# A change to a kernel

A Trainium2 kernel in raw Bass. Each change is traced through the code before it is run; then its result is given, and at the end why.

## The inputs

From the reference program:

~~~python
kernel_name = 'mk_gnn_ffn_d4_gnn_r16_d9afd5'
~~~

The reference program's inputs, by name, type and shape:

~~~text
x: float32 [625, 512]
src: int32 [20000]
dst: int32 [20000]
edge_type_32: int32 [20000]
edge_weight: float32 [20000]
edge_weight1: float32 [20000, 1]
L0_gnn_weight: float32 [8, 512, 512]
L0_gnn_bias: float32 [512]
L0_ffn_Wg: float32 [512, 16]
L0_ffn_bg: float32 [16]
L0_ffn_We: float32 [16, 512, 512]
L0_ffn_be: float32 [16, 512]
L1_gnn_W_conv: float32 [512, 128]
L1_gnn_b_conv: float32 [128]
L1_gnn_W_lin: float32 [128, 512]
L1_gnn_b_lin: float32 [512]
L1_ffn_gate_weight: float32 [1, 512, 8]
L1_ffn_experts: float32 [8, 512, 512]
L2_gnn_bases: float32 [8, 512, 512]
L2_gnn_w_comp: float32 [32, 8]
L2_gnn_h_bias: float32 [512]
L2_ffn_W_ih: float32 [4, 2048, 512]
L2_ffn_W_hh: float32 [4, 2048, 512]
L2_ffn_b_ih: float32 [4, 2048]
L2_ffn_b_hh: float32 [4, 2048]
L2_ffn_W_sel: float32 [4, 1536]
L2_ffn_b_sel: float32 [4]
L3_gnn_W1: float32 [512, 1024]
L3_gnn_att_src1: float32 [4, 256]
L3_gnn_att_dst1: float32 [4, 256]
L3_gnn_b1: float32 [1024]
L3_gnn_W2: float32 [1024, 1024]
L3_gnn_att_src2: float32 [4, 256]
L3_gnn_att_dst2: float32 [4, 256]
L3_gnn_b2: float32 [1024]
L3_gnn_fcW: float32 [1024, 512]
L3_gnn_fcb: float32 [512]
L3_ffn_r_w1: float32 [512, 128]
L3_ffn_r_b1: float32 [128]
L3_ffn_r_w2: float32 [128, 3]
L3_ffn_r_b2: float32 [3]
L3_ffn_wq0: float32 [512, 512]
L3_ffn_wk0: float32 [512, 512]
L3_ffn_wv0: float32 [512, 512]
L3_ffn_wo0: float32 [512, 512]
L3_ffn_wq1: float32 [512, 512]
L3_ffn_wk1: float32 [512, 256]
L3_ffn_wv1: float32 [512, 256]
L3_ffn_wo1: float32 [512, 512]
L3_ffn_wq2: float32 [512, 512]
L3_ffn_wk2: float32 [512, 64]
L3_ffn_wv2: float32 [512, 64]
L3_ffn_wo2: float32 [512, 512]
~~~

## The kernel

This version passes the check below. Parts that the changes do not touch are left out, as marked.

~~~python
from contextlib import ExitStack
import concourse.bass as bass
from concourse import mybir
from concourse.alu_op_type import AluOpType as ALU
F32 = mybir.dt.float32
F16 = mybir.dt.float16
BF16 = mybir.dt.bfloat16
U32 = mybir.dt.uint32
I32 = mybir.dt.int32
ACT = mybir.ActivationFunctionType
X_AXIS = mybir.AxisListType.X
RMAX = bass.bass_isa.ReduceOp.absmax
N = 625
D = 512
R = 125
NT = N // R
KC = D // 128
E = 20000
# ... lines 19 to 25 stand in the diff
def allocate(nc, ctx, I):
    B = Buffers()
    B.I = I
    def sb(name, shape, dt):
        return ctx.enter_context(nc.sbuf_tensor(name, shape, dt))
    def sem(name):
        return ctx.enter_context(nc.semaphore(name))
    B.x = sb("x", [R, NT, D], F32)
    B.xn_full = sb("xn", [128, NT * D], F32)
    B.xn = B.xn_full[0:R, :].rearrange("p (j d) -> p j d", j=NT)
    B.xnT = sb("xnT", [128, KC * N], F32)
    B.ident = sb("ident", [128, 128], F32)
    B.iota_h = sb("iota_h", [R, N], F16)
    B.iota_f = sb("iota_f", [R, N], F32)
    B.ones = sb("ones", [128, 128], F32)
    B.zero = sb("zero", [128, 512], BF16)
    B.srci = sb("srci", [R, ET], I32)
    B.w = sb("w", [R, ET], F32)
    B.srcf = sb("srcf", [R, ET], F32)
    B.dstf = sb("dstf", [R, ET], F32)
    B.cnt = sb("cnt", [R, NT, N], F32)
    B.wdeg = sb("wdeg", [R, NT], F32)
    B.stats = sb("ln_stats_sb", [R, NT, 6], F32)
    B.mv = sb("ln_mv", [R, NT, 2], F32)
    B.var = sb("ln_var_sb", [R, NT], F32)
    B.root = sb("ln_root", [R, NT], F32)
    B.rstd = sb("ln_rstd_sb", [R, NT], F32)
    B.bank = [ctx.enter_context(nc.psum_tensor(f"bank{i}", [128, 512], F32)) for i in range(8)]
    B.ln_stats, B.ln_aggr, B.ln_rstd, B.ln_norm, B.ln_turn, B.ln_xnT, B.ln_var, B.ln_sqrt = [
        sem(n) for n in ("ln_stats", "ln_aggr", "ln_rstd", "ln_norm", "ln_turn", "ln_xnT", "ln_var", "ln_sqrt")]
    B.ln_calls = 0
    return B
def load_constants(nc, B):
    I = B.I
    with ExitStack() as ctx:
        loaded = ctx.enter_context(nc.semaphore("const_loaded"))
# ... lines 62 to 123 left out
def count_edges(nc, ctx, B):
    I = B.I
    def sb(name, shape, dt):
        return here.enter_context(nc.sbuf_tensor(name, shape, dt))
    def sem(name):
        return nc.alloc_semaphore(name)
    (loaded, cast, wsplit, hot_ready, hot_used, wcols, done) = [
        sem("cnt_" + n) for n in "loaded cast wsplit hot_ready hot_used wcols done".split()]
    evac = sem("cnt_evac")
    S = N + 3
    TAIL = S - 512
    with ExitStack() as here:
# ... lines 136 to 180 left out
        def _(pe):
            for i in range(7):
                nc.tensor.matmul(B.bank[i][0:R, :], B.zero[0:R, 0:R], B.zero[0:R, :], start=True, stop=False)
            def add(k, b):
# ... lines 185 to 196 left out
def chebyshev(nc, ctx, B):
    I = B.I
    K = I["L0_gnn_weight"].shape[0]
    def sb(name, shape, dt):
        return here.enter_context(nc.sbuf_tensor(name, shape, dt))
    def sem(name):
        return nc.alloc_semaphore(name)
# ... lines 204 to 207 left out
    w_loaded = (w_loaded0, w_loaded1)
    xnT = B.xnT[:].rearrange("p (c n) -> p c n", c=KC)
    with ExitStack() as here:
        wk = sb("cheb_w", [128, 2, KC, D], F32)
        bias = sb("cheb_bias", [1, D], F32)
# ... lines 213 to 323 left out
def route_expert(nc, ctx, B):
    I = B.I
    EX = I["L0_ffn_Wg"].shape[1]
    def sb(name, shape, dt):
        return here.enter_context(nc.sbuf_tensor(name, shape, dt))
    def sem(name):
        return nc.alloc_semaphore(name)
# ... lines 331 to 334 left out
    xnT = B.xnT[:].rearrange("p (c n) -> p c n", c=KC)
    with ExitStack() as here:
# ... lines 337 to 345 left out
        score = sb("route_score", [1, EX], F32)
        total_e = sb("route_total_e", [1, 1], F32)
        inv = sb("route_inv", [1, 1], F32)
        best = sb("route_best", [1, 8], F32)
        pick = sb("route_pick", [1, 8], U32)
        gate = sb("route_gate", [1, 1], F32)
        gates = sb("route_gates", [R, 1], F32)
# ... lines 353 to 411 left out
SLOTS = 16
LOT = 4
AHEAD = 2
def gcn(nc, ctx, B):
    I = B.I
    H = I["L1_gnn_W_conv"].shape[1]
    def sb(name, shape, dt):
        return here.enter_context(nc.sbuf_tensor(name, shape, dt))
    def sem(name):
        return nc.alloc_semaphore(name)
    (loaded, deg_step, root_done, rsqrt_step, h_done, h_scaled, h_stored, idx_kept, hot_ready,
     hot_used, agg_done, agg_kept, bias_ready, bias_done, out_done) = [sem("gcn_" + n) for n in (
         "loaded deg_step root_done rsqrt_step h_done h_scaled h_stored idx_kept hot_ready "
         "hot_used agg_done agg_kept bias_ready bias_done out_done").split()]
# ... lines 426 to 428 left out
    xnT = B.xnT[:].rearrange("p (c n) -> p c n", c=KC)
    with ExitStack() as here:
# ... lines 431 to 442 left out
        rows = sb("gcn_rows", [R, SLOTS, H], F32)
# ... lines 444 to 467 left out
        def _(dve):
# ... lines 469 to 489 left out
            with dve.Fori(0, ET // SLOTS) as g:
                for i in range(SLOTS):
                    k = g * SLOTS + i
                    dve.wait_ge(hot_used, k + 1)
                    if i % LOT == 0:
                        at = (i + AHEAD * LOT) % SLOTS
# ... lines 496 to 550 left out
def choose_experts(nc, ctx, B):
    I = B.I
    EX = I["L1_ffn_experts"].shape[0]
    ROUNDS = -(-(N // EX) // 8)
    SPARE = 8 * ROUNDS - N // EX
    def sb(name, shape, dt):
        return here.enter_context(nc.sbuf_tensor(name, shape, dt))
    def sem(name):
        return nc.alloc_semaphore(name)
# ... lines 560 to 563 left out
    w_loaded = (w_loaded0, w_loaded1)
    xnT = B.xnT[:].rearrange("p (c n) -> p c n", c=KC)
    with ExitStack() as here:
        wg = sb("choose_wg", [128, KC, EX], F32)
        we = sb("choose_we", [128, 2, KC, D], F32)
        gates = sb("choose_gates", [R, NT, EX], F32)
# ... lines 570 to 577 left out
        order = sb("choose_order", [R, NT, EX], F32)
# ... lines 579 to 687 left out
def relational(nc, ctx, B):
    with nc.sbuf_tensor("rel_largest", [128, L2_BASES + 2], F32) as largest:
        B.largest = largest
        relational_rows(nc, ctx, B)
        relational_sum(nc, ctx, B)
def relational_rows(nc, ctx, B):
    I = B.I
# ... lines 695 to 699 left out
    def sb(name, shape, dt):
        return here.enter_context(nc.sbuf_tensor(name, shape, dt))
    def sem(name):
        return nc.alloc_semaphore(name)
# ... lines 704 to 707 left out
    w_loaded = (w_loaded0, w_loaded1)
# ... lines 709 to 711 left out
    B.rel_h = nc.dram_tensor("rel_h", (N * NR, D), F32, kind="Internal").ap()
    xnT = B.xnT[:].rearrange("p (c n) -> p c n", c=KC)
# ... lines 714 to 834 left out
BUFS = 4
def relational_sum(nc, ctx, B):
    I = B.I
    NR = I["c_w_compT"].shape[1]
    NB = L2_BASES
    def sb(name, shape, dt):
        return here.enter_context(nc.sbuf_tensor(name, shape, dt))
    def sem(name):
        return nc.alloc_semaphore(name)
    (loaded, idx_step, max_step, max_all, scale_step, norm_ready, hi_ready, lo_ready, hot_ready, used, bias_done,
     done) = [sem("sum_" + n) for n in (
         "loaded idx_step max_step max_all scale_step norm_ready hi_ready lo_ready hot_ready used bias_done "
         "done").split()]
    gathered = [sem(f"sum_gathered{i}") for i in range(SLOTS)]
    idx_ready = [sem(f"sum_idx_ready{i}") for i in range(SLOTS // LOT)]
    with ExitStack() as here:
        et = sb("sum_et", [R, ET], I32)
        norm = sb("sum_norm", [R, ET], F32)
        bias = sb("sum_bias", [1, D], F32)
# ... lines 854 to 856 left out
        rows = sb("sum_rows", [R, SLOTS, D], F32)
        parts = sb("sum_parts", [R, BUFS, 2, D], F16)
# ... lines 859 to 865 left out
        scale, inv = bits[0:R, 0:1].bitcast(F32), bits[0:R, 1:2].bitcast(F32)
# ... lines 867 to 886 left out
        def _(dve):
# ... lines 888 to 923 left out
            with dve.Fori(0, ET // SLOTS) as g:
                for i in range(SLOTS):
                    k = dve.snap(g * SLOTS + i)
                    dve.wait_ge(used, k + 1)
                    if i % LOT == 0:
                        at = (i + AHEAD * LOT) % SLOTS
                        nc.vector.tensor_copy(idx[:, at:at + LOT], idx_all[:, bass.ds(k + AHEAD * LOT, LOT)]
                                              ).then_inc(idx_ready[at // LOT], 1)
                    nc.vector.tensor_scalar(hot[:, i % BUFS, :], B.iota_h[:], B.dstf[:, bass.ds(k, 1)], None,
                                            ALU.is_equal).then_inc(hot_ready, 1)
                    dve.wait_ge(hi_ready, k + 1)
                    nc.vector.scalar_tensor_tensor(out=parts[:, i % BUFS, 1, :], in0=rows[:, i, :],
                                                   scalar=norm[:, bass.ds(k, 1)], in1=parts[:, i % BUFS, 0, :],
                                                   op0=ALU.mult, op1=ALU.subtract).then_inc(lo_ready, 1)
            dve.wait_ge(bias_done, 1)
            for m in range(NT):
                nc.vector.tensor_tensor(B.x[:, m, :], B.x[:, m, :], B.bank[NT][0:R, :], ALU.add
                                        ).then_inc(scale_step, 1)
            for m in range(NT):
                dve.wait_ge(scale_step, 8 + m)
                dve.wait_ge(done, m + 1)
                nc.vector.scalar_tensor_tensor(out=B.x[:, m, :], in0=B.bank[m][0:R, :], scalar=inv, in1=B.x[:, m, :],
                                               op0=ALU.mult, op1=ALU.add)
        @block.scalar
        def _(act):
            act.wait_ge(norm_ready, 1)
            with act.Fori(0, ET // SLOTS) as g:
                for i in range(SLOTS):
# ... lines 952 to 957 left out
                    nc.scalar.activation(parts[:, i % BUFS, 0, :], rows[:, i, :], ACT.Copy,
                                         scale=norm[:, bass.ds(k, 1)]).then_inc(hi_ready, 1)
        @block.tensor
        def _(pe):
            pe.wait_ge(loaded, 48)
            nc.tensor.matmul(B.bank[NT][0:R, :], B.ones[0:1, 0:R], bias[:], start=True, stop=True
# ... lines 964 to 967 left out
            with pe.Fori(0, ET // SLOTS) as g:
                for i in range(SLOTS):
                    pe.wait_ge(lo_ready, g * SLOTS + i + 1)
                    pe.wait_ge(hot_ready, g * SLOTS + i + 1)
                    for m in range(NT):
                        for a in range(2):
                            last = nc.tensor.matmul(B.bank[m][0:R, :], hot[:, i % BUFS, m * R:(m + 1) * R],
                                                    parts[:, i % BUFS, a, :], start=False, stop=False)
                    last.then_inc(used, 1)
            for m in range(NT):
                nc.tensor.matmul(B.bank[m][0:R, :], B.zero[0:R, 0:R], B.zero[0:R, :], start=False, stop=True
                                 ).then_inc(done, 1)
# ... lines 980 to 1080 stand in the diff
                                            stop=(c == KC - 1))
            last.then_inc(lx_done, 1)
BLOCKS = CELLS * KC * 4
SHIFT = 2
def lstm(nc, ctx, B):
    lstm_inputs(nc, ctx, B)
    with ExitStack() as here:
        def sb(name, shape, dt):
            return here.enter_context(nc.sbuf_tensor("lstm_" + name, shape, dt))
# ... lines 1090 to 1095 stand in the diff
        split_weights(nc, ctx, B, L)
        lstm_steps(nc, ctx, B, L)
        add_hidden(nc, ctx, B, L)
def split_weights(nc, ctx, B, L):
    I = B.I
    def sb(name, shape, dt):
        return here.enter_context(nc.sbuf_tensor("split_" + name, shape, dt))
    def sem(name):
        return nc.alloc_semaphore("split_" + name)
    (s_loaded, max_step, max_all, scale_step, scale_ready, hi_ready, lo_ready) = [sem(n) for n in (
        "s_loaded max_step max_all scale_step scale_ready hi_ready lo_ready").split()]
    w_loaded = [sem(f"w_loaded{s}") for s in range(CELLS)]
    PER = BLOCKS // CELLS
    parts = L.raw[:].bitcast(F16).rearrange("p n (a k) -> p n a k", a=2)
    with ExitStack() as here:
        mx = sb("mx", [128, CELLS], F32)
# ... lines 1112 to 1117 left out
        scale = bits[:, 0:1].bitcast(F32)
        @block.sync
        def _(sp):
            for s in range(CELLS):
                sp.dma_start(L.raw[:, SHIFT + s * PER:SHIFT + (s + 1) * PER, :], I["c_w_hh"][s]
                             ).then_inc(w_loaded[s], 16)
            sp.dma_start(L.lx, B.lx.rearrange("(a t) s -> a (t s)", a=1)).then_inc(s_loaded, 16)
            sp.dma_start(L.wsel[:], I["c_w_sel_state"]).then_inc(s_loaded, 16)
            sp.wait_ge(s_loaded, 32)
        @block.vector
        def _(dve):
            for s in range(CELLS):
                dve.wait_ge(w_loaded[s], 16)
                nc.vector.tensor_reduce(mx[:, s:s + 1], L.raw[:, SHIFT + s * PER:SHIFT + (s + 1) * PER, :].rearrange(
                    "p n k -> p (n k)"), X_AXIS, ALU.max, apply_absolute_value=True).then_inc(max_step, 1)
            dve.wait_ge(max_step, CELLS)
            nc.vector.tensor_reduce(mx1[:], mx[:], X_AXIS, ALU.max).then_inc(max_step, 1)
            dve.wait_ge(max_all, 1)
            nc.vector.tensor_scalar(expo[:], mxa[:].bitcast(I32), 23, None, ALU.logical_shift_right
                                    ).then_inc(scale_step, 1)
            dve.wait_ge(scale_step, 1)
            nc.vector.tensor_scalar(expo[:], expo[:], 32, None, ALU.max).then_inc(scale_step, 1)
            dve.wait_ge(scale_step, 2)
            nc.vector.tensor_scalar(code[:, 0:1], expo[:], -1.0, 268.0, ALU.mult, ALU.add).then_inc(scale_step, 1)
            nc.vector.tensor_scalar(code[:, 1:2], expo[:], -24.0, None, ALU.add).then_inc(scale_step, 1)
            dve.wait_ge(scale_step, 4)
# ... lines 1144 to 1149 stand in the diff
                                               in1=parts[:, n, 0, :], op0=ALU.mult, op1=ALU.subtract
                                               ).then_inc(lo_ready, 1)
        @block.gpsimd
        def _(pool):
            pool.wait_ge(max_step, CELLS + 1)
            nc.gpsimd.partition_all_reduce(mxa[:], mx1[:], 128, RMAX).then_inc(max_all, 1)
        @block.scalar
        def _(act):
            act.wait_ge(scale_ready, 1)
            for n in range(BLOCKS):
                if n >= SHIFT:
                    act.wait_ge(lo_ready, n - SHIFT + 1)
# ... lines 1162 to 1215 stand in the diff
                pool.wait_ge(h_ready, n)
                nc.gpsimd.tensor_copy(L.h[:, bass.ds(t * 4, 4)], state[:, 4:8]).then_inc(h_kept, 1)
            keep(0, 1)
            with pool.Fori(1, STEPS) as t:
                keep(t, t + 1)
# ... lines 1221 to 1235 stand in the diff
            with act.Fori(1, STEPS - 1) as t:
                activate(act.snap(t + 1))
# ... lines 1238 to 1278 stand in the diff
                    with pe.Else():
                        cell(1)
                with pe.Else():
                    with pe.If(s < 3):
# ... lines 1283 to 1308 stand in the diff
                dve.wait_ge(ig_ready, n)
                nc.vector.tensor_tensor(state[:, 0:4], fc[:], ig[:], ALU.add).then_inc(c_ready, 1)
            def weigh_h(n):
                dve.wait_ge(sig_o, n)
                nc.vector.tensor_tensor(h_weight[:], L.wsel[:, :, 4:8], act_out[:, 12:16].rearrange(
                    "p (a k) -> p a k", a=1).to_broadcast((128, CELLS, KC)), ALU.mult).then_inc(h_weight_ready, 1)
            def new_h(n):
                dve.wait_ge(tc_ready, n)
                nc.vector.scalar_tensor_tensor(out=state[:, 4:8], in0=act_out[:, 12:16], scalar=H_SCALE, in1=tc[:],
                                               op0=ALU.mult, op1=ALU.mult).then_inc(h_ready, 1)
                dve.wait_ge(h_ready, n)
                nc.vector.tensor_copy(h_parts[:, :, 0], state[:, 4:8]).then_inc(h_hi_ready, 1)
                dve.wait_ge(h_hi_ready, n)
                nc.vector.tensor_tensor(h_parts[:, :, 1], state[:, 4:8], h_parts[:, :, 0], ALU.subtract
                                        ).then_inc(h_lo_ready, 1)
            def choose(t):
                dve.wait_ge(init, 1)
                dve.wait_ge(score_done, t)
                nc.vector.max(top[:], score).then_inc(top_ready, 1)
                dve.wait_ge(init, 1)
                dve.wait_ge(top_ready, t)
# ... lines 1330 to 1370 stand in the diff
    with nc.Block() as block:
        @block.tensor
        def _(pe):
            for m in range(NT):
                for c in range(KC):
                    last = nc.tensor.transpose(B.bank[m][0:R, c * 128:(c + 1) * 128], h[:, m * R:(m + 1) * R, c],
                                               B.ident[:])
                last.then_inc(turned, 1)
        @block.vector
        def _(dve):
            for m in range(NT):
                dve.wait_ge(turned, m + 1)
                for c in range(KC):
                    x = B.x[:, m, :].rearrange("p (q c r) -> p q c r", q=4, c=KC)[:, :, c, :]
                    nc.vector.scalar_tensor_tensor(
                        out=x, in0=B.bank[m][0:R, c * 128:(c + 1) * 128].rearrange("p (q r) -> p q r", q=4),
                        scalar=1.0 / H_SCALE, in1=x, op0=ALU.mult, op1=ALU.add)
HEADS = 4
HID = 256
HH = HEADS * HID
def graph_attention(nc, ctx, B):
    I = B.I
    with ExitStack() as here:
        def sb(name, shape, dt):
            return here.enter_context(nc.sbuf_tensor(name, shape, dt))
# ... lines 1396 to 1402 left out
        xnT = B.xnT[:].rearrange("p (c n) -> p c n", c=KC)
        gat_layer(nc, ctx, B, G, 1, xnT, KC)
# ... lines 1405 to 1408 left out
def add_self_loops(nc, ctx, B, G):
    loaded, looped = [nc.alloc_semaphore("loops_" + n) for n in ("loaded", "looped")]
# ... lines 1411 to 1423 left out
def gat_layer(nc, ctx, B, G, layer, inT, kc):
    I = B.I
    def sb(name, shape, dt):
        return here.enter_context(nc.sbuf_tensor(f"gat{layer}_" + name, shape, dt))
    def sem(name):
        return nc.alloc_semaphore(f"gat{layer}_" + name)
# ... lines 1430 to 1433 left out
    with ExitStack() as here:
        w = sb("w", [128, kc, HH], F32)
        att = sb("att", [R, 2, HH], F32)
        bias = sb("bias", [R, HH], F32)
# ... lines 1438 to 1448 left out
        inv = sb("inv", [R, 4], F32)
        res = sb("res", [R, 2, HID], F32)
        block = here.enter_context(nc.Block())
        TILES = [(hd, m) for hd in range(HEADS) for m in range(NT)]
# ... lines 1453 to 1562 left out
        def _(dve):
# ... lines 1564 to 1600 left out
            def finish(i):
                hd, m = TILES[i]
                s = slice(i % 4, i % 4 + 1)
                dve.wait_ge(p_ready, i + 1)
                nc.vector.tensor_scalar(total[:, s], total[:, s], 1e-16, None, ALU.add).then_inc(step, 1)
                dve.wait_ge(step, 2 * NT + 2 * i + 1)
                nc.vector.reciprocal(inv[:, s], total[:, s]).then_inc(step, 1)
                dve.wait_ge(step, 2 * NT + 2 * i + 2)
                dve.wait_ge(out_done, i + 1)
                if i >= 2:
                    dve.wait_ge(kept, i - 1)
                nc.vector.scalar_tensor_tensor(out=res[:, i % 2, :], in0=B.bank[6 + i % 2][0:R, 0:HID],
                                               scalar=inv[:, s], in1=bias[:, hd * HID:(hd + 1) * HID],
                                               op0=ALU.mult, op1=ALU.add).then_inc(scaled, 1)
# ... lines 1615 to 1634 left out
def gat_turn(nc, ctx, B, G, layer):
    turned, kept_a, kept_v = [nc.alloc_semaphore(f"gat_turn{layer}_{n}")
# ... lines 1637 to 1660 left out
def gat_head(nc, ctx, B, G):
    I = B.I
    loaded, done = [nc.alloc_semaphore("fc_" + n) for n in ("loaded", "done")]
    C = HH // 128
    with ExitStack() as here:
        w = here.enter_context(nc.sbuf_tensor("fc_w", [128, C, D], F32))
        bias = here.enter_context(nc.sbuf_tensor("fc_bias", [1, D], F32))
# ... lines 1668 to 1686 left out
AH = 8
DK = D // AH
KV = (8, 4, 1)
def routed_attention(nc, ctx, B):
    I = B.I
    NK = len(KV)
    def sb(name, shape, dt):
        return here.enter_context(nc.sbuf_tensor("att_" + name, shape, dt))
    def sem(name):
        return nc.alloc_semaphore("att_" + name)
# ... lines 1697 to 1702 left out
    STAGES = 3
    w_loaded = [sem(f"w_loaded{i}") for i in range(STAGES)]
    xnT = B.xnT[:].rearrange("p (c n) -> p c n", c=KC)
    PAIRS = [(w, i) for w in "qkvo" for i in range(NK)]
    TILES = [(hd, m) for hd in range(AH) for m in range(NT)]
    M = len(TILES)
    with ExitStack() as here:
# ... lines 1710 to 1719 left out
        score = sb("score", [1, 8], F32)
        best = sb("best", [1, 8], F32)
        pick = sb("pick", [1, 8], U32)
# ... lines 1723 to 1735 left out
        inv = sb("inv", [R, 2], F32)
# ... lines 1737 to 1842 left out
        def _(act):
# ... lines 1844 to 1851 left out
            def expo(i):
# ... lines 1853 to 1857 left out
                nc.scalar.activation(p[:, i % 2, 0:500], B.bank[b][0:R, 0:500], ACT.Exp, bias=nmx[:, i % 2:i % 2 + 1],
                                     scale=DK ** -0.5, accum_out=s2[:, i % 2, 0:1])
                nc.scalar.activation(p[:, i % 2, 500:N], B.bank[b + 1][0:R, 0:R], ACT.Exp,
                                     bias=nmx[:, i % 2:i % 2 + 1], scale=DK ** -0.5, accum_out=s2[:, i % 2, 1:2]
# ... lines 1862 to 1882 left out
        def _(pe):
# ... lines 1884 to 1895 left out
            for n in range(2 * KC):
# ... lines 1897 to 1902 left out
                for c in range(KC):
                    wt = wmix[:, which, c, c2 * 128:(c2 + 1) * 128]
# ... lines 1905 to 1967 left out
def store(nc, ctx, B, out):
    stored = nc.alloc_semaphore("out_stored")
    with nc.Block() as block:
        @block.sync
        def _(sp):
            sp.dma_start(out.rearrange("(j p) d -> p j d", p=R), B.x[:]).then_inc(stored, 16)
            sp.wait_ge(stored, 16)
def program(nc, I, out):
    with ExitStack() as ctx:
        B = allocate(nc, ctx, I)
        load_constants(nc, B)
        for stage in (count_edges, chebyshev, route_expert, gcn, choose_experts, relational, lstm, graph_attention,
                      routed_attention):
            if stage is not count_edges:
                layernorm(nc, B)
            with nc.cleanup_on_exit():
                stage(nc, ctx, B)
        store(nc, ctx, B, out)
def lay_out(inputs):
    import numpy as np
    out = {k: np.ascontiguousarray(v) for k, v in inputs.items()}
    out["c_ident"] = np.eye(128, dtype=np.float32)
# ... lines 1990 to 2004 stand in the diff
    out["c_w_sel_state"] = np.ascontiguousarray(np.concatenate([c, h], 2))
    out["c_w_sel_x"] = np.ascontiguousarray(w[:, 1024:].reshape(4, 4, 128).transpose(2, 1, 0))
    return out
def kernel(**inputs):
    import numpy as _np
    import concourse.bacc as _bacc
    from concourse import mybir as _mybir
    from concourse.bass_utils import run_bass_kernel_spmd as _run
    nc = _bacc.Bacc("TRN2", target_bir_lowering=False, num_devices=1)
    arrays, aps = {}, {}
    for name, a in lay_out(inputs).items():
        arrays[f"in_{name}"] = a
        aps[name] = nc.dram_tensor(f"in_{name}", a.shape, _mybir.dt.from_np(a.dtype), kind="ExternalInput").ap()
    out = nc.dram_tensor("out_0", (625, 512), _mybir.dt.from_np(_np.dtype("float32")), kind="ExternalOutput").ap()
# ... lines 2019 to 2021 left out
~~~

## The check

Each version is built for the chip and then run in the instruction-level simulator with its race detector on. The run must end, and the outputs must be finite and agree with the reference within bounds. A version can fail by a data race, a semaphore race, a deadlock, NaN or inf, wrong values, a read of memory that it has not written, or a refusal by the build. The simulator fills memory that was never written with NaN and refuses most reads of bytes that still belong to an earlier tile.

## Change 1, to the kernel above

~~~diff
--- before.py
+++ after.py
@@ -19,7 +19,7 @@
 ET = E // R
 EPS = 1e-5
 BIG = 1e30
-WARM_PICK, WARM_GATES = 4, 4
+HALVES_AHEAD = 1
 H_SCALE = 1024.0
 class Buffers:
     pass
@@ -980,101 +980,120 @@
 STEPS = N
 CELLS = 4
 GC = D // 128 * 4
-CHUNK = 25
-RING = 3 * CHUNK
+GATES = 4
+XG_CHUNK = 5
+XG_SLOTS = 3
+XG_RING = XG_SLOTS * XG_CHUNK
+XG_ROWS = GATES * 4 * 3
 def lstm_inputs(nc, ctx, B):
     I = B.I
     def sb(name, shape, dt):
         return here.enter_context(nc.sbuf_tensor("xg_" + name, shape, dt))
     def sem(name):
         return nc.alloc_semaphore("xg_" + name)
-    (b_loaded, bias_ready, done, kept_a, kept_v, lx_done, lx_kept, lx_stored) = [sem(n) for n in (
-        "b_loaded bias_ready done kept_a kept_v lx_done lx_kept lx_stored").split()]
+    (b_loaded, bias_ready, done, value_ready, hi_ready, rest_ready, mid_ready, lo_ready, lx_done, lx_kept,
+     lx_stored) = [sem(n) for n in (
+         "b_loaded bias_ready done value_ready hi_ready rest_ready mid_ready lo_ready lx_done lx_kept "
+         "lx_stored").split()]
     w_loaded = [sem(f"w_loaded{i}") for i in range(2)]
-    stored = [sem(f"stored{i}") for i in range(2)]
-    B.xg = nc.dram_tensor("lstm_xg", (CELLS, 128, STEPS * GC), F32, kind="Internal").ap()
+    stored = [sem(f"stored{i}") for i in range(4)]
+    GROUPS = GATES * 4
+    TILES = GROUPS * NT
+    B.xg = nc.dram_tensor("lstm_xg", (GROUPS, 3, STEPS, 512), BF16, kind="Internal").ap()
     B.lx = nc.dram_tensor("lstm_lx", (STEPS, CELLS), F32, kind="Internal").ap()
     xnT = B.xnT[:].rearrange("p (c n) -> p c n", c=KC)
-    CUT = 313
-    LOADS = 2 * CELLS
     with ExitStack() as here:
-        w = sb("w", [128, 2, KC, GC // 2, 128], F32)
-        b_ih = sb("b_ih", [128, CELLS * GC], F32)
-        b_hh = sb("b_hh", [128, CELLS * GC], F32)
+        w = sb("w", [128, 2, KC, 512], F32)
+        b_ih = sb("b_ih", [R, GROUPS, 512], F32)
+        b_hh = sb("b_hh", [R, GROUPS, 512], F32)
         ws = sb("ws", [128, KC, CELLS], F32)
         bs = sb("bs", [1, CELLS], F32)
-        g = sb("g", [128, 2, STEPS, GC], F32)
+        value = sb("value", [R, 4, 512], F32)
+        parts = sb("parts", [R, 4, 3, 512], BF16)
         lx = sb("lx_sb", [R, NT, CELLS], F32)
         block = here.enter_context(nc.Block())
         @block.sync
         def _(sp):
-            sp.dma_start(b_ih[:], I["c_b_ih"]).then_inc(b_loaded, 16)
-            sp.dma_start(b_hh[:], I["c_b_hh"]).then_inc(b_loaded, 16)
+            sp.dma_start(w[:, 0], I["c_w_ih"][0]).then_inc(w_loaded[0], 16)
+            sp.dma_start(b_ih[:].rearrange("p g d -> p (g d)"), I["c_b_ih"].rearrange("(a d) -> a d", a=1).to_broadcast((R, 8192))).then_inc(b_loaded, 16)
+            sp.dma_start(b_hh[:].rearrange("p g d -> p (g d)"), I["c_b_hh"].rearrange("(a d) -> a d", a=1).to_broadcast((R, 8192))).then_inc(b_loaded, 16)
             sp.dma_start(ws[:], I["c_w_sel_x"]).then_inc(b_loaded, 16)
             sp.dma_start(bs[:], I["L2_ffn_b_sel"].rearrange("(a s) -> a s", a=1)).then_inc(b_loaded, 16)
-            for n in range(LOADS):
+            for n in range(1, GROUPS):
                 if n >= 2:
-                    sp.wait_ge(done, GC // 2 * (n - 1))
-                sp.dma_start(w[:, n % 2], I["c_w_ih"][n // 2, :, :, n % 2]).then_inc(w_loaded[n % 2], 16)
+                    sp.wait_ge(done, NT * (n - 1))
+                sp.dma_start(w[:, n % 2], I["c_w_ih"][n]).then_inc(w_loaded[n % 2], 16)
             sp.wait_ge(lx_kept, 1)
             sp.dma_start(B.lx.rearrange("(j p) s -> p j s", p=R), lx[:]).then_inc(lx_stored, 16)
             sp.wait_ge(lx_stored, 16)
         @block.gpsimd
         def _(pool):
-            for s in range(CELLS):
-                pool.wait_ge(kept_a, GC * (s + 1))
-                pool.wait_ge(kept_v, GC * (s + 1))
-                pool.dma_start(B.xg[s], g[:, s % 2].rearrange("p t g -> p (t g)")).then_inc(stored[s % 2], 16)
-            for i in range(2):
-                pool.wait_ge(stored[i], 16 * (CELLS // 2))
+            for i in range(TILES):
+                n, m = i // NT, i % NT
+                pool.wait_ge(lo_ready, i + 1)
+                pool.dma_start(B.xg[n, :, m * R:(m + 1) * R, :].rearrange("a t g -> t a g"), parts[:, i % 4]
+                               ).then_inc(stored[i % 4], 16)
+            for k in range(4):
+                pool.wait_ge(stored[k], 16 * (TILES // 4))
         @block.vector
         def _(dve):
+            def take(i):
+                if i >= 4:
+                    dve.wait_ge(lo_ready, i - 3)
+                dve.wait_ge(done, i + 1)
+                nc.vector.tensor_tensor(value[:, i % 4], B.bank[i % 6][0:R, :], b_ih[:, i // NT], ALU.add
+                                        ).then_inc(value_ready, 1)
+            def take_rest(i):
+                dve.wait_ge(hi_ready, i + 1)
+                nc.vector.tensor_tensor(value[:, i % 4], value[:, i % 4], parts[:, i % 4, 0], ALU.subtract
+                                        ).then_inc(rest_ready, 1)
+            def take_lo(i):
+                dve.wait_ge(mid_ready, i + 1)
+                nc.vector.tensor_tensor(parts[:, i % 4, 2], value[:, i % 4], parts[:, i % 4, 1], ALU.subtract
+                                        ).then_inc(lo_ready, 1)
             dve.wait_ge(b_loaded, 64)
             nc.vector.tensor_tensor(b_ih[:], b_ih[:], b_hh[:], ALU.add).then_inc(bias_ready, 1)
             dve.wait_ge(bias_ready, 1)
-            for s in range(CELLS):
-                if s >= 2:
-                    dve.wait_ge(stored[s % 2], 16 * (s // 2))
-                for c in range(GC):
-                    i = s * GC + c
-                    dve.wait_ge(done, i + 1)
-                    nc.vector.tensor_scalar(g[:, s % 2, CUT:STEPS, c], B.bank[2 * (i % 4) + 1][:, 0:STEPS - CUT],
-                                            b_ih[:, i:i + 1], None, ALU.add).then_inc(kept_v, 1)
+            for i in range(TILES + 2):
+                if i < TILES:
+                    take(i)
+                if 1 <= i <= TILES:
+                    take_rest(i - 1)
+                if i >= 2:
+                    take_lo(i - 2)
             dve.wait_ge(lx_done, 1)
-            nc.vector.tensor_copy(lx[:], B.bank[0][0:R, 0:NT * CELLS].rearrange("p (j s) -> p j s", j=NT)
+            nc.vector.tensor_copy(lx[:], B.bank[7][0:R, 0:NT * CELLS].rearrange("p (j s) -> p j s", j=NT)
                                   ).then_inc(lx_kept, 1)
         @block.scalar
         def _(act):
-            act.wait_ge(bias_ready, 1)
-            for s in range(CELLS):
-                if s >= 2:
-                    act.wait_ge(stored[s % 2], 16 * (s // 2))
-                for c in range(GC):
-                    i = s * GC + c
-                    act.wait_ge(done, i + 1)
-                    nc.scalar.activation(g[:, s % 2, 0:CUT, c], B.bank[2 * (i % 4)][:, 0:CUT], ACT.Identity,
-                                         bias=b_ih[:, i:i + 1]).then_inc(kept_a, 1)
+            def keep_hi(i):
+                if i >= 4:
+                    act.wait_ge(stored[i % 4], 16 * (i // 4))
+                act.wait_ge(value_ready, i + 1)
+                nc.scalar.copy(parts[:, i % 4, 0], value[:, i % 4]).then_inc(hi_ready, 1)
+            def keep_mid(i):
+                act.wait_ge(rest_ready, i + 1)
+                nc.scalar.copy(parts[:, i % 4, 1], value[:, i % 4]).then_inc(mid_ready, 1)
+            for i in range(TILES + 1):
+                if i < TILES:
+                    keep_hi(i)
+                if i >= 1:
+                    keep_mid(i - 1)
         @block.tensor
         def _(pe):
-            for i in range(CELLS * GC):
-                n = i // (GC // 2)
-                if i % (GC // 2) == 0:
+            for i in range(TILES):
+                n, m = i // NT, i % NT
+                if m == 0:
                     pe.wait_ge(w_loaded[n % 2], 16 * (n // 2 + 1))
-                if i >= 4:
-                    pe.wait_ge(kept_a, i - 3)
-                    pe.wait_ge(kept_v, i - 3)
+                if i >= 6:
+                    pe.wait_ge(value_ready, i - 5)
                 for c in range(KC):
-                    wt = w[:, n % 2, c, i % (GC // 2), :]
-                    nc.tensor.matmul(B.bank[2 * (i % 4)][:, 0:CUT], wt, xnT[:, c, 0:CUT], start=(c == 0),
-                                     stop=(c == KC - 1))
-                    last = nc.tensor.matmul(B.bank[2 * (i % 4) + 1][:, 0:N - CUT], wt, xnT[:, c, CUT:N],
+                    last = nc.tensor.matmul(B.bank[i % 6][0:R, :], xnT[:, c, m * R:(m + 1) * R], w[:, n % 2, c, :],
                                             start=(c == 0), stop=(c == KC - 1))
                 last.then_inc(done, 1)
             pe.wait_ge(b_loaded, 64)
-            pe.wait_ge(kept_a, CELLS * GC)
-            pe.wait_ge(kept_v, CELLS * GC)
-            for m in range(NT):
-                o = B.bank[0][0:R, m * CELLS:(m + 1) * CELLS]
+            for m in range(NT):
+                o = B.bank[7][0:R, m * CELLS:(m + 1) * CELLS]
                 nc.tensor.matmul(o, B.ones[0:1, 0:R], bs[:], start=True, stop=False)
                 for c in range(KC):
                     last = nc.tensor.matmul(o, xnT[:, c, m * R:(m + 1) * R], ws[:, c, :], start=False,
@@ -1090,6 +1109,7 @@
         L = Buffers()
         L.raw = sb("w", [128, BLOCKS + SHIFT, 512], F32)
         L.inv = sb("inv_scale", [128, 1], F32)
+        L.up = sb("up_scale", [128, 1], F32)
         L.wsel = sb("wsel", [128, CELLS, 8], F32)
         L.lx = B.xn_full[0:1, 0:STEPS * CELLS]
         L.h = B.xnT
@@ -1144,6 +1164,7 @@
             nc.vector.tensor_scalar(bits[:], code[:], 23, None, ALU.logical_shift_left).then_inc(scale_ready, 1)
             dve.wait_ge(scale_ready, 1)
             nc.vector.tensor_copy(L.inv[:], bits[:, 1:2].bitcast(F32)).then_inc(scale_step, 1)
+            nc.vector.tensor_scalar(L.up[:], scale, H_SCALE, None, ALU.mult).then_inc(scale_step, 1)
             for n in range(BLOCKS):
                 dve.wait_ge(hi_ready, n + 1)
                 nc.vector.scalar_tensor_tensor(out=parts[:, n, 1, :], in0=L.raw[:, n + SHIFT, :], scalar=scale,
@@ -1162,54 +1183,58 @@
                 nc.scalar.activation(parts[:, n, 0, :], L.raw[:, n + SHIFT, :], ACT.Copy, scale=scale
                                      ).then_inc(hi_ready, 1)
 def lstm_steps(nc, ctx, B, L):
+    I = B.I
     def sb(name, shape, dt):
         return here.enter_context(nc.sbuf_tensor("step_" + name, shape, dt))
     def sem(name):
         return nc.alloc_semaphore("step_" + name)
-    (init, xg_loaded, input_score_ready, score_done, top_ready, picked, xgs_ready, done_f, done_ig, done_o, summed_f,
-     summed_ig, summed_o, gates_f, gates_ig, gates_o, sig_f, sig_i, tanh_g, sig_o, fc_ready, ig_ready, c_ready,
-     tc_ready, h_weight_ready, h_ready, h_hi_ready, h_lo_ready, h_kept) = [sem(n) for n in (
-         "init xg_loaded input_score_ready score_done top_ready picked xgs_ready done_f done_ig done_o summed_f "
-         "summed_ig summed_o gates_f gates_ig gates_o sig_f sig_i tanh_g sig_o fc_ready ig_ready c_ready "
-         "tc_ready h_weight_ready h_ready h_hi_ready h_lo_ready h_kept").split()]
+    (init, cleared, rows_loaded, rows_ready, xg_loaded, injected, input_score_ready, score_done, top_ready, picked,
+     done_f, done_g, done_i, done_o, summed_f, summed_g, summed_i, summed_o, sig_f, sig_i, tanh_g, sig_o, fc_ready,
+     ig_ready, c_ready, tc_ready, h_weight_ready, h_ready, h_hi_ready, h_lo_ready, h_kept) = [sem(n) for n in (
+         "init cleared rows_loaded rows_ready xg_loaded injected input_score_ready score_done top_ready picked "
+         "done_f done_g done_i done_o summed_f summed_g summed_i summed_o sig_f sig_i tanh_g sig_o fc_ready "
+         "ig_ready c_ready tc_ready h_weight_ready h_ready h_hi_ready h_lo_ready h_kept").split()]
     w = L.raw[:, 0:BLOCKS, :].bitcast(F16).rearrange("p (s c q) (a k) -> p s c q a k", s=CELLS, c=KC, a=2)
-    part_f = (0, 4, B.bank[0], done_f, summed_f, gates_f)
-    part_ig = (4, 12, B.bank[1], done_ig, summed_ig, gates_ig)
-    part_o = (12, 16, B.bank[2], done_o, summed_o, gates_o)
-    parts = (part_f, part_ig, part_o)
-    score = B.bank[3][0:1, 0:8]
-    idle = B.bank[4]
+    part_f = (0, B.bank[0], done_f, summed_f)
+    part_g = (1, B.bank[1], done_g, summed_g)
+    part_i = (2, B.bank[2], done_i, summed_i)
+    part_o = (3, B.bank[3], done_o, summed_o)
+    parts = (part_f, part_g, part_i, part_o)
+    score = B.bank[4][0:1, 0:8]
+    halves = [(c, a) for c in range(KC) for a in range(2)]
     with ExitStack() as here:
-        xg = sb("xg", [128, CELLS, RING * GC], F32)
-        xgs = sb("xgs", [128, GC], F32)
+        xg = sb("xg", [128, XG_RING * 512], BF16)
+        rows_f = sb("rows_f", [128, GATES, 128], F32)
+        rows = sb("rows", [128, GATES, 128], BF16)
         state = sb("state", [128, 8], F32)
         h_parts = sb("h_parts", [128, KC, 32], F16)
         input_score = sb("input_score", [1, CELLS], F32)
         top = sb("top", [1, 8], F32)
         pick = sb("pick", [1, 8], U32)
         summed = sb("summed", [128, GC], F32)
-        gates = sb("gates", [128, GC], F32)
         act_out = sb("act_out", [128, GC], F32)
         tc = sb("tc", [128, 4], F32)
         h_weight = sb("h_weight", [128, CELLS, KC], F32)
         fc = sb("fc", [128, 4], F32)
         ig = sb("ig", [128, 4], F32)
         block = here.enter_context(nc.Block())
+        xg_rows = B.xg.rearrange("n a t g -> (n a) (t g)")
+        BLOCK = XG_CHUNK * 512
         @block.sync
         def _(sp):
-            for k in range(3):
-                sp.dma_start(xg[:, :, k * CHUNK * GC:(k + 1) * CHUNK * GC],
-                             B.xg[:, :, k * CHUNK * GC:(k + 1) * CHUNK * GC].rearrange("s p g -> p s g")
+            sp.dma_start(rows_f[:], I["c_xg_rows"]).then_inc(rows_loaded, 16)
+            sp.wait_ge(cleared, 1)
+            for k in range(XG_SLOTS):
+                sp.dma_start(xg[0:XG_ROWS, k * BLOCK:(k + 1) * BLOCK], xg_rows[:, k * BLOCK:(k + 1) * BLOCK]
                              ).then_inc(xg_loaded, 16)
                 sp.wait_ge(xg_loaded, 16 * (k + 1))
-            with sp.Fori(3, STEPS // CHUNK) as k:
+            with sp.Fori(XG_SLOTS, STEPS // XG_CHUNK) as k:
                 sp.wait_ge(init, 1)
                 sp.wait_ge(xg_loaded, k * 16)
-                sp.wait_ge(xgs_ready, (k - 2) * CHUNK)
-                sp.dma_start(xg[:, :, bass.ds((k % 3) * (CHUNK * GC), CHUNK * GC)],
-                             B.xg[:, :, bass.ds(k * (CHUNK * GC), CHUNK * GC)].rearrange("s p g -> p s g")
+                sp.wait_ge(injected, (k - (XG_SLOTS - 1)) * XG_CHUNK - 1)
+                sp.dma_start(xg[0:XG_ROWS, bass.ds((k % XG_SLOTS) * BLOCK, BLOCK)], xg_rows[:, bass.ds(k * BLOCK, BLOCK)]
                              ).then_inc(xg_loaded, 16)
-            sp.wait_ge(xg_loaded, STEPS // CHUNK * 16)
+            sp.wait_ge(xg_loaded, STEPS // XG_CHUNK * 16)
         @block.gpsimd
         def _(pool):
             def keep(t, n):
@@ -1221,15 +1246,20 @@
         @block.scalar
         def _(act):
             def activate(n, ahead=True):
-                act.wait_ge(gates_f, n)
-                nc.scalar.activation(act_out[:, 0:4], gates[:, 0:4], ACT.Sigmoid).then_inc(sig_f, 1)
-                act.wait_ge(gates_ig, n)
-                nc.scalar.activation(act_out[:, 4:8], gates[:, 4:8], ACT.Sigmoid).then_inc(sig_i, 1)
-                nc.scalar.activation(act_out[:, 8:12], gates[:, 8:12], ACT.Tanh).then_inc(tanh_g, 1)
+                act.wait_ge(summed_f, n)
+                nc.scalar.activation(act_out[:, 0:4], summed[:, 0:4], ACT.Sigmoid, scale=L.inv[:, 0:1]
+                                     ).then_inc(sig_f, 1)
+                act.wait_ge(summed_g, n)
+                nc.scalar.activation(act_out[:, 4:8], summed[:, 4:8], ACT.Tanh, scale=L.inv[:, 0:1]
+                                     ).then_inc(tanh_g, 1)
+                act.wait_ge(summed_i, n)
+                nc.scalar.activation(act_out[:, 8:12], summed[:, 8:12], ACT.Sigmoid, scale=L.inv[:, 0:1]
+                                     ).then_inc(sig_i, 1)
                 if ahead:
                     nc.scalar.copy(input_score[:], L.lx[:, bass.ds(n * CELLS, CELLS)]).then_inc(input_score_ready, 1)
-                act.wait_ge(gates_o, n)
-                nc.scalar.activation(act_out[:, 12:16], gates[:, 12:16], ACT.Sigmoid).then_inc(sig_o, 1)
+                act.wait_ge(summed_o, n)
+                nc.scalar.activation(act_out[:, 12:16], summed[:, 12:16], ACT.Sigmoid, scale=L.inv[:, 0:1]
+                                     ).then_inc(sig_o, 1)
                 act.wait_ge(c_ready, n)
                 nc.scalar.activation(tc[:], state[:, 0:4], ACT.Tanh).then_inc(tc_ready, 1)
             activate(1)
@@ -1238,41 +1268,54 @@
             activate(STEPS, ahead=False)
         @block.tensor
         def _(pe):
-            def keep_clock_up(products):
-                for _ in range(products):
-                    nc.tensor.matmul(idle[:], w[:, 0, 0, 0, 0, 0:128], w[:, 0, 0, 0, 0, :], start=True, stop=True)
+            def inject(part, at, stop):
+                p, bank, _, _ = part
+                return nc.tensor.matmul(bank[:], rows[:, p, :], xg[:, at], start=True, stop=stop)
+            def add_half(part, s, c, a, stop):
+                p, bank, _, _ = part
+                for q in range(4):
+                    last = nc.tensor.matmul(bank[32 * q:32 * q + 32, 128 * s:128 * s + 128], h_parts[:, c, :],
+                                            w[:, s, c, q, a, 128 * p:128 * p + 128], start=False, stop=stop,
+                                            tile_position=(0, 32 * q))
+                return last
             pe.wait_ge(init, 1)
+            pe.wait_ge(rows_ready, 1)
+            pe.wait_ge(xg_loaded, 16)
+            for part in parts:
+                inject(part, slice(0, 512), stop=True).then_inc(part[2], 1)
             with pe.Fori(1, STEPS) as t:
+                pe.wait_ge(xg_loaded, (t // XG_CHUNK + 1) * 16)
+                at = bass.ds((t % XG_RING) * 512, 512)
+                for part in parts:
+                    pe.wait_ge(part[3], t)
+                    last = inject(part, at, stop=False)
+                last.then_inc(injected, 1)
                 pe.wait_ge(init, 1)
                 pe.wait_ge(input_score_ready, t)
                 nc.tensor.matmul(score[:, 0:CELLS], B.ones[0:1, 0:1], input_score[:], start=True, stop=False)
                 pe.wait_ge(c_ready, t)
                 for k in range(KC):
                     nc.tensor.matmul(score[:, 0:CELLS], state[:, k:k + 1], L.wsel[:, :, k], start=False, stop=False)
+                pe.wait_ge(tc_ready, t)
                 pe.wait_ge(h_weight_ready, t)
-                pe.wait_ge(tc_ready, t)
                 for k in range(KC):
                     last = nc.tensor.matmul(score[:, 0:CELLS], tc[:, k:k + 1], h_weight[:, :, k], start=False,
                                             stop=(k == KC - 1))
                 last.then_inc(score_done, 1)
-                keep_clock_up(WARM_PICK - 1)
                 pe.wait_ge(init, 1)
                 pe.wait_ge(h_lo_ready, t)
-                keep_clock_up(1)
+                for s in range(CELLS):
+                    for part in parts:
+                        for c, a in halves[:HALVES_AHEAD]:
+                            add_half(part, s, c, a, stop=False)
                 pe.wait_ge(init, 1)
                 pe.wait_ge(picked, t)
                 s = pe.value_load(pick[0:1, 0:1])
                 def cell(s):
-                    for first, end, bank, done, _, _ in parts:
-                        for c in range(KC):
-                            for a in range(2):
-                                for q in range(4):
-                                    last = nc.tensor.matmul(
-                                        bank[32 * q:32 * q + 32, 0:32 * (end - first)], h_parts[:, c, :],
-                                        w[:, s, c, q, a, 32 * first:32 * end],
-                                        start=(c == 0 and a == 0), stop=(c == KC - 1 and a == 1),
-                                        tile_position=(0, 32 * q))
-                        last.then_inc(done, 1)
+                    for part in parts:
+                        for c, a in halves[HALVES_AHEAD:]:
+                            last = add_half(part, s, c, a, stop=(c == KC - 1 and a == 1))
+                        last.then_inc(part[2], 1)
                 with pe.If(s < 2):
                     with pe.If(s < 1):
                         cell(0)
@@ -1283,26 +1326,19 @@
                         cell(2)
                     with pe.Else():
                         cell(3)
-                keep_clock_up(WARM_GATES)
         @block.vector
         def _(dve):
-            def add_rows(part, t):
-                first, end, bank, done, summed_part, _ = part
-                dve.wait_ge(done, t)
-                nc.vector.tensor_reduce(summed[:, first:end], bank[:, 0:32 * (end - first)].rearrange(
+            def add_rows(part, s, n):
+                p, bank, done, summed_part = part
+                dve.wait_ge(done, n)
+                nc.vector.tensor_reduce(summed[:, 4 * p:4 * p + 4], bank[:, bass.ds(s * 128, 128)].rearrange(
                     "p (b r) -> p b r", r=32), X_AXIS, ALU.add, apply_transpose=True).then_inc(summed_part, 1)
-            def add_input(part, t):
-                first, end, _, _, summed_part, gates_part = part
-                dve.wait_ge(summed_part, t)
-                nc.vector.scalar_tensor_tensor(out=gates[:, first:end], in0=summed[:, first:end],
-                                               scalar=L.inv[:, 0:1], in1=xgs[:, first:end], op0=ALU.mult,
-                                               op1=ALU.add).then_inc(gates_part, 1)
             def forget(n):
                 dve.wait_ge(sig_f, n)
                 nc.vector.tensor_tensor(fc[:], act_out[:, 0:4], state[:, 0:4], ALU.mult).then_inc(fc_ready, 1)
             def new_i(n):
+                dve.wait_ge(tanh_g, n)
                 dve.wait_ge(sig_i, n)
-                dve.wait_ge(tanh_g, n)
                 nc.vector.tensor_tensor(ig[:], act_out[:, 4:8], act_out[:, 8:12], ALU.mult).then_inc(ig_ready, 1)
             def new_c(n):
                 dve.wait_ge(fc_ready, n)
@@ -1330,41 +1366,30 @@
                 nc.vector.max_index(pick[:], top[:], score).then_inc(picked, 1)
                 dve.wait_ge(init, 1)
                 dve.wait_ge(picked, t)
-                s = dve.value_load(pick[0:1, 0:1], min_val=0, max_val=CELLS - 1)
-                dve.wait_ge(xg_loaded, (t // CHUNK + 1) * 16)
-                nc.vector.tensor_copy(xgs[:], xg[:, bass.ds(s, 1), bass.ds((t % RING) * GC, GC)]
-                                      ).then_inc(xgs_ready, 1)
-            def finish(t, n):
-                add_rows(part_f, t)
-                dve.wait_ge(xgs_ready, t)
-                add_input(part_f, t)
-                add_rows(part_ig, t)
+                return dve.value_load(pick[0:1, 0:1], min_val=0, max_val=CELLS - 1)
+            def finish(s, t, n):
+                add_rows(part_f, s, n)
+                add_rows(part_g, s, n)
                 forget(n)
-                add_input(part_ig, t)
-                add_rows(part_o, t)
+                add_rows(part_i, s, n)
+                add_rows(part_o, s, n)
                 new_i(n)
-                add_input(part_o, t)
-                dve.wait_ge(h_kept, t)
+                if t is not None:
+                    dve.wait_ge(h_kept, t)
                 new_c(n)
                 weigh_h(n)
                 new_h(n)
+            nc.vector.memset(xg[:], 0.0).then_inc(cleared, 1)
             nc.vector.memset(score, -3e38)
             nc.vector.memset(state[:], 0.0)
             nc.vector.memset(h_parts[:], 0.0).then_inc(init, 1)
             dve.wait_ge(init, 1)
-            dve.wait_ge(xg_loaded, 16)
-            for first, end, _, _, _, gates_part in parts:
-                nc.vector.tensor_copy(gates[:, first:end], xg[:, 0, first:end]).then_inc(gates_part, 1)
-            forget(1)
-            new_i(1)
-            new_c(1)
-            weigh_h(1)
-            new_h(1)
-            choose(1)
-            with dve.Fori(1, STEPS - 1) as t:
-                finish(t, t + 1)
-                choose(t + 1)
-            finish(STEPS - 1, STEPS)
+            dve.wait_ge(rows_loaded, 16)
+            nc.vector.tensor_scalar(rows[:], rows_f[:], L.up[:, 0:1], None, ALU.mult).then_inc(rows_ready, 1)
+            finish(0, None, 1)
+            with dve.Fori(1, STEPS) as t:
+                s = choose(t)
+                finish(s, t, t + 1)
 def add_hidden(nc, ctx, B, L):
     turned = nc.alloc_semaphore("hidden_turned")
     h = L.h[:].rearrange("p (t c) -> p t c", c=KC)
@@ -1990,15 +2015,18 @@
     out["c_w_compT"] = np.ascontiguousarray(out.pop("L2_gnn_w_comp").T)
     out["c_same16"] = np.tile(np.eye(16, dtype=np.float32), (8, 1))
     out["c_sel4"] = np.kron(np.eye(4, dtype=np.float32), np.ones((1, 125), np.float32))
-    order = [1, 0, 2, 3]
+    order = [1, 2, 0, 3]
     w = out.pop("L2_ffn_W_ih").reshape(4, 4, 4, 4, 32, 4, 128)[:, order]
-    w = w.transpose(0, 6, 5, 1, 3, 2, 4).reshape(4, 128, 4, 2, 8, 128)
-    out["c_w_ih"] = np.ascontiguousarray(w)
+    out["c_w_ih"] = np.ascontiguousarray(w.transpose(1, 2, 6, 5, 0, 3, 4).reshape(16, 128, 4, 512))
     w = out.pop("L2_ffn_W_hh").reshape(4, 4, 4, 4, 32, 4, 4, 32)[:, order]
     out["c_w_hh"] = np.ascontiguousarray(w.transpose(0, 5, 7, 6, 2, 1, 3, 4).reshape(4, 128, 16, 512))
     for name in ("b_ih", "b_hh"):
         b = out.pop("L2_ffn_" + name).reshape(4, 4, 4, 4, 32)[:, order]
-        out["c_" + name] = np.ascontiguousarray(b.transpose(2, 4, 0, 1, 3).reshape(128, 64))
+        out["c_" + name] = np.ascontiguousarray(b.transpose(1, 2, 0, 3, 4).reshape(8192))
+    rows = np.zeros((128, 4, 128), np.float32)
+    for n in range(16):
+        rows[3 * n:3 * n + 3, n // 4, 32 * (n % 4)] = 1.0
+    out["c_xg_rows"] = rows
     w = out.pop("L2_ffn_W_sel")
     h, c = (w[:, i * 512:(i + 1) * 512].reshape(4, 4, 4, 32).transpose(1, 3, 0, 2).reshape(128, 4, 4)
             for i in range(2))
~~~

### Trace

1. Hunks in order.
- Constants: `WARM_PICK, WARM_GATES` go, `HALVES_AHEAD = 1` comes.
- `lstm_inputs`: 16 groups by 5 tiles = 80 tiles, banks 0-5 and 7, `value`, `parts`, `stored[0..3]`; `B.xg` becomes BF16 (16, 3, 625, 512).
- `lstm` and `split_weights`: new `L.up`, one more `scale_step` increment.
- `lstm_steps`: `xg` ring of 15 steps, `rows_f`/`rows`, `cleared`, `rows_loaded`, `rows_ready`, `injected`; gates in banks 0-3, score in bank 4; ACT reads `summed` with `scale=L.inv`; PE injects, adds one half for every cell, then the rest for the picked one; DVE `finish(s, t, n)`.
- `lay_out`: gate order [1, 2, 0, 3], new `c_w_ih`, `c_b_*`, `c_xg_rows`.

2. Is a weight slot overwritten early? Load n waits `done >= NT * (n - 1)`: n=2 waits 5 (tiles 0-4, group 0), n=15 waits 70 (groups 0-13). The same slot held group n-2. PE waits `16 * (n // 2 + 1)`: group 0 needs 16, group 15 needs 128 on `w_loaded[1]`, eight loads. Only one load per semaphore is outstanding. `b_loaded` has four loads, 64. All agree.

3. Input banks. Tile 6 writes bank 0 and waits `value_ready >= 1`, which is tile 0's evacuation; tile 79 waits 74, tile 73. The selection product uses bank 7, which no tile uses, so dropping the `kept_a`/`kept_v` waits leaves no pair exposed. Its five starts follow completed groups on disjoint columns, and a start clears bits, not data, as the Trainium skill's PSUM page states.

4. Split pipeline. `take(4)` waits `lo_ready >= 1`, tile 0's last read of `value[0]`. `take_rest` waits `hi_ready`, so ACT has read the original value; `keep_mid` waits `rest_ready`; `take_lo` waits `mid_ready`. Could `take_lo(4)` write `parts[0]` while the DMA reads it? `keep_hi(4)` waits `stored[0] >= 16`, and hi, rest, mid, lo chain from it. Each `stored` semaphore therefore has one DMA in flight. Final count: 80/4 = 20, 320. DVE iteration i needs hi(i-1) and mid(i-2), both from ACT iteration i-1; ACT iteration i needs value(i) and rest(i-1), issued by DVE iteration i ahead of any later ACT need. At the end, iteration 80 does rest(79) and lo(78), and iteration 81 does lo(79). No cycle.

5. Layouts. `c_w_ih` transposes to (gate, q, k, c, cell, b, r): group n = 4*gate+q, columns cell*128+32*b+r, contraction c*128+k as in `xnT`. Bias goes to (gate, q, cell, b, r), same columns. `c_w_hh` has columns (gate, b, r), so `128 * p` selects gate p, landing on `32 * q` rows and `128 * s` columns. `c_xg_rows` maps rows 3n..3n+2 to gate n//4, partition 32*(n%4). `xg_rows` flattens (n a), giving 3n+a. The transposed reduce yields [32q+r, 4p+b]. Gate order is f, g, i, o: Tanh on columns 4:8, Sigmoid on the others; the `ig` product reads both middle parts. All match.

6. Scaling. Scale's biased exponent is 268-expo, inverse's is expo-24; their product is 2^-10, so scale*1024*inv = 1. `L.up` is a power of two, exact in BF16. `L.up` reads `scale` after `scale_ready >= 1`; the extra `scale_step` comes after the printed waits up to 4. Its reader is in the next Block, the same handoff as `L.inv`. Three BF16 parts keep about fp32 precision.

7. Space in the step phase: old `xg` 4*75*16*4 = 19200 bytes, plus `xgs` and `gates` 128, total 19328. New: 15360 + 2048 + 1024 = 18432, plus `L.up` 4. It shrinks. The input phase takes w 16384, biases 65536, value 8192, parts 12288, about 100 KiB over a base near 51 KiB; it fits.

8. Are the upper rows of the ring defined? The inject reads all 128 partitions, the DMA fills 48. `nc.vector.memset(xg[:], 0.0)` covers the rest; SP waits `cleared` before loading, and PE waits `xg_loaded`. `rows` is written before `rows_ready`, and its source after `rows_loaded >= 16`.

9. Ring reuse. Load k=3 overwrites steps 0-4 and waits `injected >= 4`; that counts t=4, and step 0 precedes it on PE, which completes matmuls in order. k=124 waits 609, the last step of chunk 121. SP waits `k * 16` first, so one load at a time. PE at t=5 needs 32, at t=15 needs 64, at t=624 needs 2000 = 125*16. Ring offset at t=15 is 0. The `- 1` looked like an early release, but `injected` starts counting at t=1, so it is exact.

10. Gate banks. At t the injects wait `summed_* >= t`; step 0 makes these 1 via `finish(0, None, 1)`. `start=True` then covers 128 partitions by 512 columns and sets the bits, so `start=False` halves add. Unpicked cells get only c=0, a=0 and are never read; the picked one gets halves 1-7, with stop on the last. DVE reads `bass.ds(s * 128, 128)`, at most 384:512, after `done >= t+1`. While DVE reads bank 0, PE writes banks 1-3; the next inject waits. Whether a never-stopped cell region bothers the simulator is something the Trainium skill does not say; on the chip the stop flag has no effect.

11. Operand reuse. `h_parts` is rewritten by `new_h(t+1)` only after DVE waited `done_o >= t+1`, so the cell's products have finished. Before that PE had waited `c_ready`, `tc_ready`, `h_weight_ready` and `h_lo_ready`, so `state`, `tc`, `h_weight` are free too. `summed` is rewritten after `done`, which follows `tc_ready` t, after ACT's reads. `pick` is rewritten after `score_done` t+1, after PE's load of it. `state[:, 4:8]` waits `h_kept >= t`; at n=1 there is nothing to keep.

12. Progress. ACT order f, g, i, o matches DVE's `add_rows` order, with `forget` needing only sig_f. `input_score_ready` reaches 624 and PE waits up to 624. `choose(t)` runs 1..624, `finish` up to n=625, matching `activate(STEPS, ahead=False)`. No cycle. ACT's `[P,1]` scale, PSUM-plus-SBUF adds on DVE, and BF16 operands on both sides of the inject are legal.

13. Weighing: no fault found. The riskiest new access is the DMA overwriting the ring under the injects, closed by `sp.wait_ge(injected, (k - (XG_SLOTS - 1)) * XG_CHUNK - 1)`. The remaining doubt is group bookkeeping for the unpicked cells. The forecast is a pass.

Verdict before the run: it passes the check (chance of passing: 80 in 100).

### Result

The version passed the check. It also gave the right result on a Trainium2 chip.

## Why change 1 passed

A near version failed with a data race:

~~~text
RaceCondition: Single-core race (core 0)
WRITE(xg_value) without proper synchronization with prior op READ(xg_value) which is DVE instruction #1574, but this WRITE is only synchronized with DVE instructions through #1573.
Prior Instruction I-4729 : DVE TensorTensor wait:S[xg_mid_ready]>=1 out=[dt.bfloat16@xg_parts_set+1024:[[6144, 125], [1, 512]]] in=[dt.float32@xg_value_set:[[2048, 125], [1, 512]], dt.bfloat16@xg_parts_set+512:[[6144, 125], [1, 512]]] op=AluOpType.subtract  update:S[xg_lo_ready]++1
[cut]
~~~

From that version to this one:

~~~diff
--- before.py
+++ after.py
@@ -1039,4 +1039,6 @@
         def _(dve):
             def take(i):
+                if i >= 4:
+                    dve.wait_ge(lo_ready, i - 3)
                 dve.wait_ge(done, i + 1)
                 nc.vector.tensor_tensor(value[:, i % 4], B.bank[i % 6][0:R, :], b_ih[:, i // NT], ALU.add
@@ -1267,7 +1269,7 @@
         @block.tensor
         def _(pe):
-            def inject(part, at):
+            def inject(part, at, stop):
                 p, bank, _, _ = part
-                return nc.tensor.matmul(bank[:], rows[:, p, :], xg[:, at], start=True, stop=False)
+                return nc.tensor.matmul(bank[:], rows[:, p, :], xg[:, at], start=True, stop=stop)
             def add_half(part, s, c, a, stop):
                 p, bank, _, _ = part
@@ -1281,5 +1283,5 @@
             pe.wait_ge(xg_loaded, 16)
             for part in parts:
-                inject(part, slice(0, 512)).then_inc(part[2], 1)
+                inject(part, slice(0, 512), stop=True).then_inc(part[2], 1)
             with pe.Fori(1, STEPS) as t:
                 pe.wait_ge(xg_loaded, (t // XG_CHUNK + 1) * 16)
@@ -1287,5 +1289,5 @@
                 for part in parts:
                     pe.wait_ge(part[3], t)
-                    last = inject(part, at)
+                    last = inject(part, at, stop=False)
                 last.then_inc(injected, 1)
                 pe.wait_ge(init, 1)
~~~

The tightest place is the reuse of the four `value` slots in `lstm_inputs`. DVE issues `take(i)`, `take_rest(i - 1)`, `take_lo(i - 2)`, so `take(4)` writes slot 0 after `take_lo(0)` and `take_lo(1)` have been issued. Issue alone does not show that `take_lo(0)` has finished reading slot 0. What orders the pair is `if i >= 4: dve.wait_ge(lo_ready, i - 3)`: at i = 4 it asks for 1, which is `take_lo(0)`; at i = 79 it asks for 76, which is `take_lo(75)`, the last reader of slot 3.

The near version lacks that wait. Its message names the read as I-4729, a DVE TensorTensor that waits on `xg_mid_ready` >= 1, reads `xg_value_set` at slot 0 and `xg_parts_set+512`, and writes `xg_parts_set+1024`. That is `take_lo(0)`. The write's own line is cut, so it is likely `take(4)`, the next writer of slot 0. The rule comes from the message: the write was synchronized with DVE only through #1573, while the read is #1574, so issue order alone does not synchronize a later DVE write with an earlier DVE read; here the pair needs a wait or an explicit drain between them. The skill's VectorE page measures only same-engine read-after-write, so the near version's effect on a chip is not run and not settled here.

The slots of `parts` are guarded separately by `act.wait_ge(stored[i % 4], 16 * (i // 4))`.

The trace in hindsight. The forecast was right. Step 4 decided it: "`take(4)` waits `lo_ready >= 1`, tile 0's last read of `value[0]`" is exactly the pair behind the near version's race. Step 13 ranked the ring load as the riskiest access instead; its wait also recounts correctly, 4 at k = 3 and 609 at k = 124. The doubt left open in step 10, the unpicked cells' columns, whose own products carry no `stop=True`, is settled for this version in the simulator, and the separate chip run gave the right result too.

To carry over. When a software pipeline on one engine rotates through a few buffers, find the last reader of each slot and check that the next writer is ordered behind that reader, for example by its own wait on that reader's semaphore, by a chain from such a wait, or by an explicit drain, even when both run on VectorE.
